# Schedule of the selector sums on the tensor engine, with part of the first dense layer moved into the round loop

A Trainium2 kernel in raw Bass, reviewed for correctness before it was run.

## The reference

~~~python
import numpy as np
import jax
import jax.numpy as jnp
def _softmax(x, axis=-1):
    return jax.nn.softmax(x, axis=axis)
def _gelu(x):
    return jax.nn.gelu(x, approximate=True)
def _silu(x):
    return jax.nn.silu(x)
def _sigmoid(x):
    return jax.nn.sigmoid(x)
def _layernorm(x, axis=-1, eps=1e-05):
    m = jnp.mean(x, axis=axis, keepdims=True)
    v = jnp.var(x, axis=axis, keepdims=True)
    return (x - m) / jnp.sqrt(v + eps)
def _scatter_add(tgt, idx, src, axis=0):
    return tgt.at[idx].add(src)
def _segment_sum(src, seg, n):
    return jax.ops.segment_sum(src, seg, n)
kernel_name = 'mk_dlrm_tower_d1_rec_r8_2623c5'
def setup_inputs(seed: int=0):
    np.random.seed(seed)
    _w = jnp.asarray
    def _rec_inputs():
        import jax
        import jax.numpy as jnp
        _tk = jax.random.key(seed)
        dense_ctx = jax.random.normal(jax.random.fold_in(_tk, 190), (512, 16), jnp.float32)
        ids = jnp.stack([jax.random.randint(jax.random.fold_in(_tk, 200 + f), (512,), 0, v, jnp.int32) for f, v in enumerate([125000, 12500, 1000, 1000, 1000, 125000, 1250, 12500, 1250, 12500, 12500, 125000, 1000, 12500, 1250, 12500, 1250, 1000, 1250, 1250, 1250, 1250, 1250, 1250, 1000, 1250, 12500, 1000, 1000, 1000, 1250, 1250, 1000, 1000, 1000, 1000, 1000, 1000, 1250, 1250])], axis=1)
        tbl_0 = 0.05 * jax.random.normal(jax.random.fold_in(_tk, 500 + 0), (125000, 64), jnp.float32)
        tbl_1 = 0.05 * jax.random.normal(jax.random.fold_in(_tk, 500 + 1), (12500, 64), jnp.float32)
        tbl_2 = 0.05 * jax.random.normal(jax.random.fold_in(_tk, 500 + 2), (1000, 64), jnp.float32)
        tbl_3 = 0.05 * jax.random.normal(jax.random.fold_in(_tk, 500 + 3), (1000, 64), jnp.float32)
        tbl_4 = 0.05 * jax.random.normal(jax.random.fold_in(_tk, 500 + 4), (1000, 64), jnp.float32)
        tbl_5 = 0.05 * jax.random.normal(jax.random.fold_in(_tk, 500 + 5), (125000, 64), jnp.float32)
        tbl_6 = 0.05 * jax.random.normal(jax.random.fold_in(_tk, 500 + 6), (1250, 64), jnp.float32)
        tbl_7 = 0.05 * jax.random.normal(jax.random.fold_in(_tk, 500 + 7), (12500, 64), jnp.float32)
        tbl_8 = 0.05 * jax.random.normal(jax.random.fold_in(_tk, 500 + 8), (1250, 64), jnp.float32)
        tbl_9 = 0.05 * jax.random.normal(jax.random.fold_in(_tk, 500 + 9), (12500, 64), jnp.float32)
        tbl_10 = 0.05 * jax.random.normal(jax.random.fold_in(_tk, 500 + 10), (12500, 64), jnp.float32)
        tbl_11 = 0.05 * jax.random.normal(jax.random.fold_in(_tk, 500 + 11), (125000, 64), jnp.float32)
        tbl_12 = 0.05 * jax.random.normal(jax.random.fold_in(_tk, 500 + 12), (1000, 64), jnp.float32)
        tbl_13 = 0.05 * jax.random.normal(jax.random.fold_in(_tk, 500 + 13), (12500, 64), jnp.float32)
        tbl_14 = 0.05 * jax.random.normal(jax.random.fold_in(_tk, 500 + 14), (1250, 64), jnp.float32)
        tbl_15 = 0.05 * jax.random.normal(jax.random.fold_in(_tk, 500 + 15), (12500, 64), jnp.float32)
        tbl_16 = 0.05 * jax.random.normal(jax.random.fold_in(_tk, 500 + 16), (1250, 64), jnp.float32)
        tbl_17 = 0.05 * jax.random.normal(jax.random.fold_in(_tk, 500 + 17), (1000, 64), jnp.float32)
        tbl_18 = 0.05 * jax.random.normal(jax.random.fold_in(_tk, 500 + 18), (1250, 64), jnp.float32)
        tbl_19 = 0.05 * jax.random.normal(jax.random.fold_in(_tk, 500 + 19), (1250, 64), jnp.float32)
        tbl_20 = 0.05 * jax.random.normal(jax.random.fold_in(_tk, 500 + 20), (1250, 64), jnp.float32)
        tbl_21 = 0.05 * jax.random.normal(jax.random.fold_in(_tk, 500 + 21), (1250, 64), jnp.float32)
        tbl_22 = 0.05 * jax.random.normal(jax.random.fold_in(_tk, 500 + 22), (1250, 64), jnp.float32)
        tbl_23 = 0.05 * jax.random.normal(jax.random.fold_in(_tk, 500 + 23), (1250, 64), jnp.float32)
        tbl_24 = 0.05 * jax.random.normal(jax.random.fold_in(_tk, 500 + 24), (1000, 64), jnp.float32)
        tbl_25 = 0.05 * jax.random.normal(jax.random.fold_in(_tk, 500 + 25), (1250, 64), jnp.float32)
        tbl_26 = 0.05 * jax.random.normal(jax.random.fold_in(_tk, 500 + 26), (12500, 64), jnp.float32)
        tbl_27 = 0.05 * jax.random.normal(jax.random.fold_in(_tk, 500 + 27), (1000, 64), jnp.float32)
        tbl_28 = 0.05 * jax.random.normal(jax.random.fold_in(_tk, 500 + 28), (1000, 64), jnp.float32)
        tbl_29 = 0.05 * jax.random.normal(jax.random.fold_in(_tk, 500 + 29), (1000, 64), jnp.float32)
        tbl_30 = 0.05 * jax.random.normal(jax.random.fold_in(_tk, 500 + 30), (1250, 64), jnp.float32)
        tbl_31 = 0.05 * jax.random.normal(jax.random.fold_in(_tk, 500 + 31), (1250, 64), jnp.float32)
        tbl_32 = 0.05 * jax.random.normal(jax.random.fold_in(_tk, 500 + 32), (1000, 64), jnp.float32)
        tbl_33 = 0.05 * jax.random.normal(jax.random.fold_in(_tk, 500 + 33), (1000, 64), jnp.float32)
        tbl_34 = 0.05 * jax.random.normal(jax.random.fold_in(_tk, 500 + 34), (1000, 64), jnp.float32)
        tbl_35 = 0.05 * jax.random.normal(jax.random.fold_in(_tk, 500 + 35), (1000, 64), jnp.float32)
        tbl_36 = 0.05 * jax.random.normal(jax.random.fold_in(_tk, 500 + 36), (1000, 64), jnp.float32)
        tbl_37 = 0.05 * jax.random.normal(jax.random.fold_in(_tk, 500 + 37), (1000, 64), jnp.float32)
        tbl_38 = 0.05 * jax.random.normal(jax.random.fold_in(_tk, 500 + 38), (1250, 64), jnp.float32)
        tbl_39 = 0.05 * jax.random.normal(jax.random.fold_in(_tk, 500 + 39), (1250, 64), jnp.float32)
        _rk = jax.random.fold_in(_tk, 7)
        W_top1 = 0.0354441 * jax.random.normal(jax.random.fold_in(_tk, 801), (796, 512), jnp.float32)
        W_top2 = 0.0441942 * jax.random.normal(jax.random.fold_in(_tk, 802), (512, 256), jnp.float32)
        W_top3 = 0.0625 * jax.random.normal(jax.random.fold_in(_tk, 803), (256, 1), jnp.float32)
        b_top1 = jnp.zeros((512,), jnp.float32)
        b_top2 = jnp.zeros((256,), jnp.float32)
        return (dense_ctx, ids, tbl_0, tbl_1, tbl_2, tbl_3, tbl_4, tbl_5, tbl_6, tbl_7, tbl_8, tbl_9, tbl_10, tbl_11, tbl_12, tbl_13, tbl_14, tbl_15, tbl_16, tbl_17, tbl_18, tbl_19, tbl_20, tbl_21, tbl_22, tbl_23, tbl_24, tbl_25, tbl_26, tbl_27, tbl_28, tbl_29, tbl_30, tbl_31, tbl_32, tbl_33, tbl_34, tbl_35, tbl_36, tbl_37, tbl_38, tbl_39, W_top1, b_top1, W_top2, b_top2, W_top3)
    dense_ctx, ids, tbl_0, tbl_1, tbl_2, tbl_3, tbl_4, tbl_5, tbl_6, tbl_7, tbl_8, tbl_9, tbl_10, tbl_11, tbl_12, tbl_13, tbl_14, tbl_15, tbl_16, tbl_17, tbl_18, tbl_19, tbl_20, tbl_21, tbl_22, tbl_23, tbl_24, tbl_25, tbl_26, tbl_27, tbl_28, tbl_29, tbl_30, tbl_31, tbl_32, tbl_33, tbl_34, tbl_35, tbl_36, tbl_37, tbl_38, tbl_39, W_top1, b_top1, W_top2, b_top2, W_top3 = _rec_inputs()
    def _L0_rec_setup():
        import jax, jax.numpy as jnp
        import numpy as np
        def _pair_indices(num_fields):
            i_idx, j_idx = np.triu_indices(num_fields, k=1)
            return (jnp.asarray(i_idx), jnp.asarray(j_idx))
        key = jax.random.key(seed)
        k1, k2 = jax.random.split(key)
        B, F, D = (256, 40, 64)
        P = F * (F - 1) // 2
        x = jax.random.normal(k1, (B, F, D), dtype=jnp.float32)
        W = jax.random.normal(k2, (P, D, D), dtype=jnp.float32) * (1.0 / np.sqrt(D))
        return {'x': x, 'W': W}
    _L0_rec_all = _L0_rec_setup()
    _L0_rec_in = {k: v for k, v in _L0_rec_all.items() if k in ('W',)}
    del _L0_rec_all
    return {'dense_ctx': dense_ctx, 'ids': ids, 'tbl_0': tbl_0, 'tbl_1': tbl_1, 'tbl_2': tbl_2, 'tbl_3': tbl_3, 'tbl_4': tbl_4, 'tbl_5': tbl_5, 'tbl_6': tbl_6, 'tbl_7': tbl_7, 'tbl_8': tbl_8, 'tbl_9': tbl_9, 'tbl_10': tbl_10, 'tbl_11': tbl_11, 'tbl_12': tbl_12, 'tbl_13': tbl_13, 'tbl_14': tbl_14, 'tbl_15': tbl_15, 'tbl_16': tbl_16, 'tbl_17': tbl_17, 'tbl_18': tbl_18, 'tbl_19': tbl_19, 'tbl_20': tbl_20, 'tbl_21': tbl_21, 'tbl_22': tbl_22, 'tbl_23': tbl_23, 'tbl_24': tbl_24, 'tbl_25': tbl_25, 'tbl_26': tbl_26, 'tbl_27': tbl_27, 'tbl_28': tbl_28, 'tbl_29': tbl_29, 'tbl_30': tbl_30, 'tbl_31': tbl_31, 'tbl_32': tbl_32, 'tbl_33': tbl_33, 'tbl_34': tbl_34, 'tbl_35': tbl_35, 'tbl_36': tbl_36, 'tbl_37': tbl_37, 'tbl_38': tbl_38, 'tbl_39': tbl_39, 'W_top1': W_top1, 'b_top1': b_top1, 'W_top2': W_top2, 'b_top2': b_top2, 'W_top3': W_top3, 'L0_rec_W': _L0_rec_in['W']}
def reference(dense_ctx, ids, tbl_0, tbl_1, tbl_2, tbl_3, tbl_4, tbl_5, tbl_6, tbl_7, tbl_8, tbl_9, tbl_10, tbl_11, tbl_12, tbl_13, tbl_14, tbl_15, tbl_16, tbl_17, tbl_18, tbl_19, tbl_20, tbl_21, tbl_22, tbl_23, tbl_24, tbl_25, tbl_26, tbl_27, tbl_28, tbl_29, tbl_30, tbl_31, tbl_32, tbl_33, tbl_34, tbl_35, tbl_36, tbl_37, tbl_38, tbl_39, W_top1, b_top1, W_top2, b_top2, W_top3, L0_rec_W):
    import jax
    import jax.numpy as jnp
    def _L0_rec_ref(x, W):
        import jax, jax.numpy as jnp
        import numpy as np
        def _pair_indices(num_fields):
            i_idx, j_idx = np.triu_indices(num_fields, k=1)
            return (jnp.asarray(i_idx), jnp.asarray(j_idx))
        B, F, D = x.shape
        i_idx, j_idx = _pair_indices(F)
        vi = x[:, i_idx, :]
        vj = x[:, j_idx, :]
        viW = jnp.einsum('bpd,pde->bpe', vi, W)
        out = jnp.einsum('bpe,bpe->bp', viW, vj)
        return out
    e = jnp.stack([tbl_0[ids[:, 0]], tbl_1[ids[:, 1]], tbl_2[ids[:, 2]], tbl_3[ids[:, 3]], tbl_4[ids[:, 4]], tbl_5[ids[:, 5]], tbl_6[ids[:, 6]], tbl_7[ids[:, 7]], tbl_8[ids[:, 8]], tbl_9[ids[:, 9]], tbl_10[ids[:, 10]], tbl_11[ids[:, 11]], tbl_12[ids[:, 12]], tbl_13[ids[:, 13]], tbl_14[ids[:, 14]], tbl_15[ids[:, 15]], tbl_16[ids[:, 16]], tbl_17[ids[:, 17]], tbl_18[ids[:, 18]], tbl_19[ids[:, 19]], tbl_20[ids[:, 20]], tbl_21[ids[:, 21]], tbl_22[ids[:, 22]], tbl_23[ids[:, 23]], tbl_24[ids[:, 24]], tbl_25[ids[:, 25]], tbl_26[ids[:, 26]], tbl_27[ids[:, 27]], tbl_28[ids[:, 28]], tbl_29[ids[:, 29]], tbl_30[ids[:, 30]], tbl_31[ids[:, 31]], tbl_32[ids[:, 32]], tbl_33[ids[:, 33]], tbl_34[ids[:, 34]], tbl_35[ids[:, 35]], tbl_36[ids[:, 36]], tbl_37[ids[:, 37]], tbl_38[ids[:, 38]], tbl_39[ids[:, 39]]], axis=1)
    z = _L0_rec_ref(e, L0_rec_W)
    z = z.reshape(z.shape[0], -1)
    h = jnp.concatenate([z, dense_ctx], axis=1)
    h = jnp.maximum(h @ W_top1 + b_top1, 0.0)
    h = jnp.maximum(h @ W_top2 + b_top2, 0.0)
    y = h @ W_top3
    return y
_drawn_inputs = setup_inputs
def setup_inputs(seed=0):
    import zlib
    import numpy as np
    out = dict(_drawn_inputs(seed))
    spreads = {'b_top1': (0.0, 0.1), 'b_top2': (0.0, 0.1)}
    factors = {}
    for name, (base, spread) in spreads.items():
        noise = np.random.default_rng([zlib.crc32(name.encode()), seed]).standard_normal(out[name].shape)
        drawn = base * np.exp(spread * noise) if base else spread * noise
        out[name] = jnp.asarray(drawn.astype(out[name].dtype))
    for name, factor in factors.items():
        out[name] = (out[name] * factor).astype(out[name].dtype)
    return out
~~~

## The kernel before

This version passed the check below.

~~~python
from contextlib import ExitStack
import concourse.bass as bass
from concourse import mybir
F32 = mybir.dt.float32
I32 = mybir.dt.int32
I16 = mybir.dt.int16
BF16 = mybir.dt.bfloat16
ALU = mybir.AluOpType
ACT = mybir.ActivationFunctionType
ROWS = 128
BANK = 512
FIELDS = 40
DIM = 64
BATCH = 512
DENSE = 16
CHUNKS = BATCH // ROWS
UNITS = FIELDS // 2
QUAD = 32
ROUND = 4
DUO_SLOTS = 3
PROD_ROUNDS = 4
PROD_SLOTS = PROD_ROUNDS * ROUND
LAG = 2
GATHER_SLOTS = 6
W_SLOTS = 8
PAIRED = 14
QUADS = (UNITS - PAIRED) // 2
BLOCK_ROUNDS = QUAD // 4
GATHER_LEAD = 2
FOLD_LEAD = 6
FOLDED = range(9, 20)
GATHERED_FIRST = 16
ROUND_GATHERS = [4] * 24
LATE_GATHERS = [1, 1, 2, 1, 1, 3, 1, 2, 1, 2, 1]
UNADDED = [29]
def pair_index(i, j):
    return i * FIELDS - i * (i + 1) // 2 + (j - i - 1)
HOT_FIELDS = [2, 3, 4, 12, 17, 24, 27, 28]
HOT_UNITS = len(HOT_FIELDS) // 2
LANES = 128
WARM_UP = 8
PARTS = 3
FIELD_ORDER = HOT_FIELDS + [f for f in range(FIELDS) if f not in HOT_FIELDS]
def fields_of(u):
    return FIELD_ORDER[2 * u], FIELD_ORDER[2 * u + 1]
class Plan:
    def __init__(self):
        pairs = []
        for u in range(PAIRED):
            pairs += [("pair", k, u) for k in range(u - u % 2)]
            if u % 4 == 3:
                pairs += self.mixed(u)
        full = len(pairs) // ROUND
        self.rounds = [pairs[i * ROUND:(i + 1) * ROUND] for i in range(full)]
        self.quad_start = []
        inside = pairs[full * ROUND:]
        for c in range(QUADS):
            u = PAIRED + 2 * c
            self.quad_start.append(len(self.rounds))
            if u % 4 == 2:
                inside += self.mixed(u + 1)
            if len(inside) == ROUND:
                self.rounds.append(inside)
                inside = []
            for k in range(0, u, 2):
                self.rounds.append([("low", k, c), ("low", k + 1, c), ("high", k, c), ("high", k + 1, c)])
        if inside:
            self.rounds.append(inside)
        assert all(len(r) == ROUND for r in self.rounds[:-1])
        self.duos = [d for r in self.rounds for d in r]
        self.blocks = -(-len(self.rounds) // BLOCK_ROUNDS)
        assert len(self.rounds) == BLOCK_ROUNDS * (self.blocks - 1) + 1 and ROUND * 4 + DENSE == QUAD
        self.gather_times()
        self.added = [r for r in range(self.quad_start[0], len(self.rounds)) if self.is_quad(r) and r not in UNADDED]
    def gather_times(self):
        parts = 2 * CHUNKS
        after = [0] * GATHERED_FIRST
        for r, count in enumerate(ROUND_GATHERS + LATE_GATHERS):
            after += [max(ROUND * r - 1, 1)] * count
        assert len(ROUND_GATHERS) == self.quad_start[0] + 1 and len(after) == parts * (UNITS - HOT_UNITS)
        self.gather_after = after
        for u in range(HOT_UNITS + GATHERED_FIRST // parts, UNITS):
            assert after[parts * (u + 1 - HOT_UNITS) - 1] + GATHER_LEAD <= self.transposed_at(u)
        for u in range(PAIRED, UNITS):
            assert self.transposed_at(u) // ROUND + 2 <= self.quad_start[(u - PAIRED) // 2]
    def mixed(self, u):
        return [(f"mix{n}", u - 3, u) for n in range(3)]
    def by_pe(self, u):
        return len([v for v in range(HOT_UNITS, u + 1) if v not in FOLDED])
    def is_quad(self, r):
        return self.rounds[r][0][0] == "low"
    def first_round(self, u):
        if u >= PAIRED:
            return self.quad_start[(u - PAIRED) // 2]
        return next(d for d, duo in enumerate(self.duos) if u in duo[1:]) // ROUND
    def transposed_at(self, u):
        if u <= HOT_UNITS:
            return 0
        if u >= FOLDED.start:
            lead = GATHER_LEAD if u < FOLDED.start + 3 else FOLD_LEAD
            gathered = self.gather_after[2 * CHUNKS * (u + 1 - HOT_UNITS) - 1] + lead
            return max(ROUND * -(-gathered // ROUND), self.transposed_at(u - 1) // ROUND * ROUND + ROUND)
        return next(d for d, duo in enumerate(self.duos) if u in duo[1:])
    def tile_pairs(self, d, half):
        kind, k, c = self.duos[d]
        if kind.startswith("mix"):
            row, columns = self.mixture(kind, k)[half]
            return tuple((fields_of(row)[half], fields_of(unit)[field], slice(0, DIM)) for unit, field in columns)
        i = fields_of(k)[half]
        if kind == "pair":
            return tuple((i, j, slice(0, DIM)) for j in fields_of(c))
        part = slice(0, DIM // 2) if kind == "low" else slice(DIM // 2, DIM)
        u = PAIRED + 2 * c
        return tuple((i, j, part) for j in fields_of(u) + fields_of(u + 1))
    def mixture(self, kind, k):
        m = k + 2
        return {
            "mix0": ((k, ((k + 1, 0), (k + 1, 1))), (m, ((m + 1, 0), (m + 1, 1)))),
            "mix1": ((m, ((m, 1), (m + 1, 1))), (k, ((k, 0), (k + 1, 0)))),
            "mix2": ((m + 1, ((m, 0), (m + 1, 1))), (k + 1, ((k, 1), (k + 1, 0)))),
        }[kind]
    def place(self, d, half):
        r, n = divmod(d, ROUND)
        row = 4 * (r % BLOCK_ROUNDS)
        if not self.is_quad(r):
            row += 2 * (n // 2)
        return r // BLOCK_ROUNDS, 2 * (n % 2) + half, row
def dlrm_tower(nc, ids, hot_ids, lane_rows, tables, w1_in, w2_in, head_in, dense_in, w_in, identity, selector, out):
    plan = Plan()
    NBLK = plan.blocks
    H1 = w1_in.shape[2]
    H2 = w2_in.shape[2]
    M1, M2 = H1 // ROWS, H2 // ROWS
    with ExitStack() as ctx:
        def sb(name, shape, dt=F32):
            return ctx.enter_context(nc.sbuf_tensor(name, shape, dt))
        def psum(name, shape):
            return ctx.enter_context(nc.psum_tensor(name, shape, F32))
        def sem(name):
            return ctx.enter_context(nc.semaphore(name))
        ids_sb = sb("ids_sb", [ROWS, CHUNKS, FIELDS], I32)
        ident = sb("ident", [ROWS, ROWS])
        select = sb("select", [ROWS, 2, 2 * QUAD])
        per_lane = lane_rows.shape[1]
        lane_rows_sb = sb("lane_rows_sb", [LANES, per_lane])
        gathered = sb("gathered", [ROWS, GATHER_SLOTS, CHUNKS, 2 * DIM])
        x = sb("x", [ROWS, UNITS, BATCH])
        x_mix = sb("x_mix", [ROWS, 4, BATCH])
        x_quad = sb("x_quad", [ROWS, 2 * QUADS, BATCH])
        x_fold = sb("x_fold", [ROWS, 2, CHUNKS, 2 * DIM])
        w = sb("w", [ROWS, W_SLOTS, ROUND, ROWS])
        prod = sb("prod", [ROWS, PROD_SLOTS, 2, BATCH])
        zT = sb("zT", [ROWS, NBLK, BATCH])
        last_z = sb("last_z", [ROWS, BATCH])
        zeros = last_z[:, :].bitcast(BF16)
        w1 = sb("w1", [ROWS, NBLK, H1])
        w2 = sb("w2", [ROWS, M1, H2])
        head = sb("head", [ROWS, M1 + M2 + M2 * QUAD])
        y_out = sb("y_out", [ROWS, BATCH // 4])
        hot = [prod[:, n // 2, n % 2, :].bitcast(BF16) for n in range(PROD_SLOTS)]
        hot += [x[:, u, :].bitcast(BF16) for u in range(HOT_UNITS, UNITS)]
        hot_tables = [prod[:, PROD_SLOTS - 1 - u, :, :] for u in range(HOT_UNITS)]
        hot_ids_sb = [prod[:, PROD_SLOTS - 1 - HOT_UNITS - u // 2, u % 2, :].bitcast(I16) for u in range(HOT_UNITS)]
        hot_rest = [x_quad[:, 2 * u:2 * u + 2, :] for u in range(QUADS)] + [zT[:, 0:2, :]]
        hot_last = [zT[:, 2 + u, :].bitcast(BF16) for u in range(HOT_UNITS)]
        assert HOT_UNITS * per_lane <= len(hot) and HOT_UNITS <= len(hot_rest) and 2 + HOT_UNITS < NBLK
        h1 = [prod[:, m // 2, m % 2, :] for m in range(M1)]
        h2 = [prod[:, M1 // 2 + m // 2, m % 2, :] for m in range(M2)]
        batch_halves = [slice(0, BATCH // 2), slice(BATCH // 2, BATCH)]
        b1, b2, w3 = head[:, 0:M1], head[:, M1:M1 + M2], head[:, M1 + M2:]
        y_ps = psum("y_ps", [ROWS, DUO_SLOTS, 2, BANK])
        z_ps = psum("z_ps", [ROWS, BANK])
        t_ps = psum("t_ps", [ROWS, BANK])
        hot_ps = [y_ps[:, 2, 0, :], y_ps[:, 2, 1, :], y_ps[:, 1, 0, :], t_ps[:, :]][4 - HOT_UNITS:]
        h1_ps = [t_ps[:, :], y_ps[:, 0, 0, :], y_ps[:, 0, 1, :], y_ps[:, 1, 0, :]]
        h2_ps = [[y_ps[:, 1, 1, :], y_ps[:, 2, 0, :]], h1_ps[0:2]]
        out_ps = y_ps[:, 2, 1, 0:BATCH // 4]
        first_ps = z_ps
        assert M1 == len(h1_ps) and M2 == len(h2_ps[0])
        ids_loaded = sem("ids_loaded")
        ident_loaded = sem("ident_loaded")
        select_loaded = sem("select_loaded")
        head_loaded = sem("head_loaded")
        w1_loaded = sem("w1_loaded")
        dense_loaded = sem("dense_loaded")
        first_half_loaded = sem("first_half_loaded")
        lane_rows_loaded = sem("lane_rows_loaded")
        hot_ids_loaded = [sem(f"hot_ids_loaded{u}") for u in range(HOT_UNITS)]
        hot_tables_loaded = [sem(f"hot_tables_loaded{u}") for u in range(HOT_UNITS)]
        zeros_ready = sem("zeros_ready")
        hot_ready = sem("hot_ready")
        rest_ready = sem("rest_ready")
        last_ready = sem("last_ready")
        hot_picked = sem("hot_picked")
        w_loaded = [sem(f"w_loaded{s}") for s in range(W_SLOTS)]
        unit_gathered = [sem(f"unit_gathered{s}") for s in range(GATHER_SLOTS)]
        unit_transposed = sem("unit_transposed")
        unit_folded = sem("unit_folded")
        x_ready = sem("x_ready")
        quad_ready = sem("quad_ready")
        mix_ready = sem("mix_ready")
        y_ready = sem("y_ready")
        prod_ready = sem("prod_ready")
        added = sem("added")
        accumulated = [sem(f"accumulated{n}") for n in range(PROD_ROUNDS)]
        summed = sem("summed")
        z_saved = sem("z_saved")
        last_copied = sem("last_copied")
        h1_summed = sem("h1_summed")
        h1_ready = sem("h1_ready")
        h2_summed = sem("h2_summed")
        h2_ready = sem("h2_ready")
        out_summed = sem("out_summed")
        out_ready = sem("out_ready")
        out_stored = sem("out_stored")
        block = ctx.enter_context(nc.Block())
        def upper(numbers):
            return numbers.bitcast(BF16)[:, :, 1::2]
        def copy_last(engine, m):
            for q in range(4):
                at = m * QUAD + ROUND * q
                engine.dma_start(zT[at:at + ROUND, NBLK - 1, :],
                                 last_z[q * QUAD:q * QUAD + ROUND, :]).then_inc(last_copied, 16)
        @block.sync
        def _(sp):
            for u in range(HOT_UNITS):
                sp.dma_start(hot_ids_sb[u],
                             hot_ids[u:u + 1, :].broadcast_to([LANES, 2 * BATCH])).then_inc(hot_ids_loaded[u], 16)
                if u == 0:
                    sp.wait_ge(hot_ids_loaded[0], 16)
            sp.dma_start(ident[:, :], identity).then_inc(ident_loaded, 16)
            for r in range(len(plan.rounds)):
                slot = r % W_SLOTS
                if r == 0:
                    sp.wait_ge(x_ready, 1)
                if r >= W_SLOTS:
                    sp.wait_ge(y_ready, ROUND * (r - W_SLOTS + 1))
                duos = len(plan.rounds[r])
                sp.dma_start(w[:, slot, 0:duos, :],
                             w_in[:, ROUND * r:ROUND * r + duos, :]).then_inc(w_loaded[slot], 16)
            sp.wait_ge(z_saved, NBLK)
            for m in range(M1 // 2):
                copy_last(sp, m)
            sp.wait_ge(out_ready, 1)
            sp.dma_start(out.rearrange("(q b) o -> q (b o)", q=4), y_out[0:ROWS:QUAD, :]).then_inc(out_stored, 16)
            sp.wait_ge(out_stored, 16)
        @block.gpsimd
        def _(pool):
            pool.wait_ge(ids_loaded, 16)
            def gather(g):
                u, part = divmod(g, 2 * CHUNKS)
                s, c = divmod(part, CHUNKS)
                f = fields_of(u)[s]
                slot = u % GATHER_SLOTS
                if part == 0 and u >= HOT_UNITS + GATHER_SLOTS:
                    pool.wait_ge(x_ready, u - GATHER_SLOTS + 1)
                if plan.gather_after[g - first]:
                    pool.wait_ge(prod_ready, plan.gather_after[g - first])
                nc.gpsimd.indirect_dma_start(
                    gathered[:, slot, c, s * DIM:(s + 1) * DIM], None, tables[f][:, :],
                    bass.IndirectOffsetOnAxis(ap=ids_sb[:, c, f:f + 1], axis=0),
                ).then_inc(unit_gathered[slot], 16)
            first = 2 * CHUNKS * HOT_UNITS
            done = 0
            def gather_up_to(products):
                start = done
                end = start
                while end < len(plan.gather_after) and plan.gather_after[end] < products:
                    gather(first + end)
                    end += 1
                return end
            for r in range(len(plan.rounds)):
                if r in plan.added:
                    done = gather_up_to(ROUND * r + ROUND - 1)
                    nth = plan.added.index(r)
                    low = ROUND * r % PROD_SLOTS
                    pool.wait_ge(prod_ready, ROUND * r + 3)
                    if nth >= PROD_ROUNDS:
                        pool.wait_ge(accumulated[nth % PROD_ROUNDS], 16 * (nth // PROD_ROUNDS))
                    nc.gpsimd.dma_start(prod[:, low, :, :], prod[:, low + 2, :, :],
                                        accum_op=ALU.add).then_inc(accumulated[nth % PROD_ROUNDS], 16)
                    done = gather_up_to(ROUND * r + ROUND)
                    pool.wait_ge(prod_ready, ROUND * r + 4)
                    nc.gpsimd.tensor_tensor(prod[:, low + 1, :, :], prod[:, low + 1, :, :], prod[:, low + 3, :, :],
                                            ALU.add).then_inc(added, 1)
                else:
                    done = gather_up_to(ROUND * r + ROUND)
        @block.scalar
        def _(act):
            act.dma_start(lane_rows_sb[:, :], lane_rows).then_inc(lane_rows_loaded, 16)
            act.dma_start(ids_sb[:, :, :], ids).then_inc(ids_loaded, 16)
            half = per_lane // 2 * DIM
            for s, f in enumerate(fields_of(0)):
                act.dma_start(hot_tables[0][:, s, :half], tables[f][:, :half]).then_inc(first_half_loaded, 16)
            for s, f in enumerate(fields_of(0)):
                act.dma_start(hot_tables[0][:, s, half:], tables[f][:, half:]).then_inc(hot_tables_loaded[0], 16)
            act.wait_ge(hot_ids_loaded[0], 16)
            for u in range(1, HOT_UNITS):
                for s, f in enumerate(fields_of(u)):
                    act.dma_start(hot_tables[u][:, s, :], tables[f]).then_inc(hot_tables_loaded[u], 16)
            act.dma_start(select[:, :, :], selector).then_inc(select_loaded, 16)
            act.dma_start(head[:, :], head_in).then_inc(head_loaded, 16)
            for m in range(M1):
                act.dma_start(zT[(m + 1) * QUAD - DENSE:(m + 1) * QUAD, NBLK - 1, :],
                              dense_in).then_inc(dense_loaded, 16)
            def save_x(u):
                if u < HOT_UNITS:
                    act.wait_ge(hot_picked, u + 1)
                    nc.scalar.copy(x[:, u, :], hot_ps[u]).then_inc(x_ready, 1)
                elif u not in FOLDED:
                    act.wait_ge(unit_transposed, plan.by_pe(u))
                    bank = first_ps if u == HOT_UNITS else t_ps
                    nc.scalar.copy(x[:, u, :], bank[:, :]).then_inc(x_ready, 1)
                else:
                    act.wait_ge(unit_folded, u - FOLDED.start + 1)
                    for e in range(ROWS // QUAD):
                        for b in range(ROWS // QUAD):
                            to = x[e * QUAD:(e + 1) * QUAD, u, :].rearrange("e (c b) -> e c b", c=CHUNKS)
                            last = nc.scalar.copy(to[:, :, b * QUAD:(b + 1) * QUAD],
                                                  x_fold[b * QUAD:(b + 1) * QUAD, u % 2, :, e * QUAD:(e + 1) * QUAD])
                    last.then_inc(x_ready, 1)
                if u >= PAIRED:
                    act.wait_ge(x_ready, u + 1)
                    for s in range(2):
                        for h in range(2):
                            n = 2 * (u % 2) + s
                            last = nc.scalar.copy(x_quad[n * QUAD:(n + 1) * QUAD, u - PAIRED - u % 2 + h, :],
                                                  x[s * DIM + h * QUAD:s * DIM + (h + 1) * QUAD, u, :])
                    last.then_inc(quad_ready, 1)
            def save_mixture(k):
                if k:
                    before = next(d for d, duo in enumerate(plan.duos) if duo[0] == "mix2" and duo[1] == k - 4)
                    act.wait_ge(prod_ready, before + 1)
                act.wait_ge(x_ready, k + 4)
                for n, kind in enumerate(("mix1", "mix2")):
                    for half, (_, columns) in enumerate(plan.mixture(kind, k)):
                        for side, (unit, field) in enumerate(columns):
                            copied = nc.scalar.copy(x_mix[side * DIM:(side + 1) * DIM, 2 * n + half, :],
                                                    x[field * DIM:(field + 1) * DIM, unit, :])
                copied.then_inc(mix_ready, 1)
            def save_z(b):
                act.wait_ge(summed, BLOCK_ROUNDS * (b + 1))
                nc.scalar.copy(zT[:, b, :], z_ps[:, :]).then_inc(z_saved, 1)
            for r in range(len(plan.rounds)):
                for d in range(ROUND * r, ROUND * r + len(plan.rounds[r])):
                    for u in range(UNITS):
                        if plan.transposed_at(u) == d:
                            save_x(u)
                            if u % 4 == 3:
                                save_mixture(u - 3)
                if r == 12:
                    act.dma_start(w1[:, :, :], w1_in).then_inc(w1_loaded, 16)
                    act.dma_start(w2[:, :, :], w2_in).then_inc(w1_loaded, 16)
                if (r - LAG) % BLOCK_ROUNDS == BLOCK_ROUNDS - 1 and r >= LAG:
                    save_z((r - LAG) // BLOCK_ROUNDS)
            if (len(plan.rounds) - LAG) // BLOCK_ROUNDS < NBLK - 1:
                save_z(NBLK - 2)
            act.wait_ge(summed, len(plan.rounds))
            nc.scalar.copy(last_z[:, :], z_ps[:, :]).then_inc(z_saved, 1)
            act.wait_ge(z_saved, NBLK)
            for m in range(M1 // 2, M1):
                copy_last(act, m)
            act.wait_ge(head_loaded, 16)
            for m in range(M1):
                act.wait_ge(h1_summed, m + 1)
                nc.scalar.activation(h1[m], h1_ps[m], ACT.Relu, bias=b1[:, m:m + 1]).then_inc(h1_ready, 1)
            for n, part in enumerate(batch_halves):
                for m in range(M2):
                    act.wait_ge(h2_summed, M2 * n + m + 1)
                    nc.scalar.activation(h2[m][:, part], h2_ps[n][m][:, part], ACT.Relu,
                                         bias=b2[:, m:m + 1]).then_inc(h2_ready, 1)
            act.wait_ge(out_summed, 2)
            nc.scalar.copy(y_out[:, :], out_ps).then_inc(out_ready, 1)
        @block.vector
        def _(dve):
            def one_hot(u, chunks):
                dve.wait_ge(hot_ids_loaded[u], 16)
                for q in chunks:
                    nc.vector.tensor_scalar(hot[per_lane * u + q], hot_ids_sb[u], lane_rows_sb[:, q:q + 1], None,
                                            ALU.is_equal).then_inc(hot_ready, 1)
            half = per_lane // 2
            def split_rest(u, columns):
                nc.vector.tensor_tensor(hot_rest[u][:, :, columns], hot_tables[u][:, :, columns],
                                        upper(hot_tables[u])[:, :, columns], ALU.subtract).then_inc(rest_ready, 1)
            def split_last(u, columns):
                nc.vector.tensor_tensor(hot_last[u].rearrange("p (s n) -> p s n", s=2)[:, :, columns],
                                        hot_rest[u][:, :, columns], upper(hot_rest[u])[:, :, columns],
                                        ALU.subtract).then_inc(last_ready, 1)
            nc.vector.memset(zeros[:, :], 0.0).then_inc(zeros_ready, 1)
            dve.wait_ge(lane_rows_loaded, 16)
            every = list(range(per_lane))
            lower_half, upper_half = slice(0, half * DIM), slice(half * DIM, per_lane * DIM)
            one_hot(0, every[:half])
            dve.wait_ge(first_half_loaded, 32)
            split_rest(0, lower_half)
            dve.wait_ge(hot_tables_loaded[0], 32)
            split_rest(0, upper_half)
            one_hot(0, every[half:])
            dve.wait_ge(rest_ready, 1)
            split_last(0, lower_half)
            dve.wait_ge(rest_ready, 2)
            split_last(0, upper_half)
            for u in range(1, HOT_UNITS):
                early = 3 if u == 1 else 0
                one_hot(u, every[:early])
                dve.wait_ge(hot_tables_loaded[u], 32)
                split_rest(u, slice(0, per_lane * DIM))
                one_hot(u, every[early:])
                dve.wait_ge(rest_ready, u + 2)
                split_last(u, slice(0, per_lane * DIM))
            def fold_unit(u):
                turn = (u - HOT_UNITS) // GATHER_SLOTS + 1
                dve.wait_ge(unit_gathered[u % GATHER_SLOTS], 16 * 2 * CHUNKS * turn)
                dve.wait_ge(x_ready, u - 1)
                nc.vector.transpose(x_fold[:, u % 2, :, :],
                                    gathered[:, u % GATHER_SLOTS, :, :]).then_inc(unit_folded, 1)
            have = {"x": 0, "quads": 0}
            for d, (kind, k, c) in enumerate(plan.duos):
                r = d // ROUND
                for u in FOLDED:
                    if plan.transposed_at(u) == d:
                        fold_unit(u)
                if kind in ("low", "high"):
                    if c >= have["quads"]:
                        have["quads"] = c + 1
                        dve.wait_ge(quad_ready, 2 * have["quads"])
                    n = 2 * c if kind == "low" else 2 * c + 1
                    factor = x_quad[:, n:n + 1, :].broadcast_to([ROWS, 2, BATCH])
                else:
                    if c >= have["x"]:
                        have["x"] = c + 1
                        dve.wait_ge(x_ready, have["x"])
                    if kind == "pair":
                        factor = x[:, c:c + 1, :].broadcast_to([ROWS, 2, BATCH])
                    elif kind == "mix0":
                        factor = x[:, k + 1:k + 4:2, :]
                    else:
                        dve.wait_ge(mix_ready, k // 4 + 1)
                        n = 0 if kind == "mix1" else 2
                        factor = x_mix[:, n:n + 2, :]
                dve.wait_ge(y_ready, d + 1)
                if d % ROUND == 0 and r >= PROD_ROUNDS:
                    dve.wait_ge(summed, r - PROD_ROUNDS + 1)
                nc.vector.tensor_tensor(prod[:, d % PROD_SLOTS, :, :], y_ps[:, d % DUO_SLOTS, :, :], factor,
                                        ALU.mult).then_inc(prod_ready, 1)
        @block.tensor
        def _(pe):
            def pick_rows(u, q, part):
                for s in range(2):
                    if part == PARTS - 1:
                        at = s * per_lane * DIM + q * DIM
                        weights = hot_last[u][:, at:at + DIM]
                    else:
                        weights = upper((hot_tables[u], hot_rest[u])[part])[:, s, q * DIM:(q + 1) * DIM]
                    last = nc.tensor.matmul(hot_ps[u][s * DIM:(s + 1) * DIM, :], weights,
                                            hot[per_lane * u + q][:, s * BATCH:(s + 1) * BATCH],
                                            start=q == 0 and part == 0,
                                            stop=q == per_lane - 1 and part == PARTS - 1)
                return last
            def warm_up():
                pe.wait_ge(zeros_ready, 1)
                for _ in range(WARM_UP):
                    nc.tensor.matmul(y_ps[:, 0, 0, :], zeros[:, 0:ROWS], zeros[:, 0:BANK], start=True, stop=True)
            def pick_first():
                half = per_lane // 2
                pe.wait_ge(first_half_loaded, 32)
                for q in range(half):
                    pe.wait_ge(hot_ready, q + 1)
                    pick_rows(0, q, 0)
                pe.wait_ge(rest_ready, 1)
                for q in range(half):
                    pick_rows(0, q, 1)
                pe.wait_ge(hot_tables_loaded[0], 32)
                pe.wait_ge(rest_ready, 2)
                for q in range(half, per_lane):
                    pe.wait_ge(hot_ready, q + 1)
                    pick_rows(0, q, 0)
                    pick_rows(0, q, 1)
                pe.wait_ge(last_ready, 1)
                for q in range(half):
                    pick_rows(0, q, 2)
                pe.wait_ge(last_ready, 2)
                for q in range(half, per_lane):
                    last = pick_rows(0, q, 2)
                last.then_inc(hot_picked, 1)
            def pick_unit(u):
                early = 3 if u == 1 else 0
                pe.wait_ge(hot_tables_loaded[u], 32)
                for q in range(early):
                    pe.wait_ge(hot_ready, per_lane * u + q + 1)
                    pick_rows(u, q, 0)
                pe.wait_ge(rest_ready, u + 2)
                for q in range(per_lane):
                    if q >= early:
                        pe.wait_ge(hot_ready, per_lane * u + q + 1)
                        pick_rows(u, q, 0)
                    pick_rows(u, q, 1)
                if u == HOT_UNITS - 1:
                    transpose_unit(HOT_UNITS)
                pe.wait_ge(last_ready, u + 2)
                for q in range(per_lane):
                    last = pick_rows(u, q, 2)
                last.then_inc(hot_picked, 1)
            def transpose_unit(u):
                turn = (u - HOT_UNITS) // GATHER_SLOTS + 1
                if u == HOT_UNITS:
                    pe.wait_ge(ident_loaded, 16)
                pe.wait_ge(unit_gathered[u % GATHER_SLOTS], 16 * 2 * CHUNKS * turn)
                if u == HOT_UNITS:
                    bank = first_ps
                else:
                    bank = t_ps
                    pe.wait_ge(x_ready, u)
                for c in range(CHUNKS):
                    last = nc.tensor.transpose(bank[:, c * ROWS:(c + 1) * ROWS],
                                               gathered[:, u % GATHER_SLOTS, c, :], ident[:, :])
                last.then_inc(unit_transposed, 1)
            have = {"x": 0}
            def interact(d):
                kind, k, c = plan.duos[d]
                r = d // ROUND
                if d % ROUND == 0:
                    pe.wait_ge(w_loaded[r % W_SLOTS], 16 * (r // W_SLOTS + 1))
                units = [row for row, _ in plan.mixture(kind, k)] if kind.startswith("mix") else [k, k]
                need = max(units) + 1
                if d == 1:
                    need = max(need, HOT_UNITS - 1)
                if need > have["x"]:
                    pe.wait_ge(x_ready, need)
                    have["x"] = need
                if d >= DUO_SLOTS:
                    pe.wait_ge(prod_ready, d - DUO_SLOTS + 1)
                for half in range(2):
                    rows = slice(half * DIM, half * DIM + DIM)
                    last = nc.tensor.matmul(y_ps[:, d % DUO_SLOTS, half, :], w[rows, r % W_SLOTS, d % ROUND, :],
                                            x[rows, units[half], :], start=True, stop=True)
                last.then_inc(y_ready, 1)
            def sum_round(r):
                b, _, row = plan.place(ROUND * r, 0)
                quad = plan.is_quad(r)
                if row == 0 and b:
                    pe.wait_ge(z_saved, b)
                closes = row == QUAD - 4 or r == len(plan.rounds) - 1
                if r in plan.added:
                    nth = plan.added.index(r)
                    pe.wait_ge(added, nth + 1)
                    pe.wait_ge(accumulated[nth % PROD_ROUNDS], 16 * (nth // PROD_ROUNDS + 1))
                    duos = range(ROUND * r, ROUND * r + 2)
                else:
                    duos = range(ROUND * r, ROUND * r + len(plan.rounds[r]))
                    pe.wait_ge(prod_ready, duos[-1] + 1)
                for d in duos:
                    for half in range(2):
                        _, q, row = plan.place(d, half)
                        last = nc.tensor.matmul(z_ps[q * QUAD:(q + 1) * QUAD, :],
                                                select[:, 1 if quad else 0, QUAD - row:2 * QUAD - row],
                                                prod[:, d % PROD_SLOTS, half, :],
                                                start=(r % BLOCK_ROUNDS == 0 and d < ROUND * r + 2),
                                                stop=closes and d >= duos[-1] - 1)
                last.then_inc(summed, 1)
            def layer1(m, blocks, first=False, last=False):
                for b in blocks:
                    rows = slice(m * QUAD, (m + 1) * QUAD) if b == NBLK - 1 else slice(0, ROWS)
                    done = nc.tensor.matmul(h1_ps[m], w1[rows, b, m * ROWS:(m + 1) * ROWS], zT[rows, b, :],
                                            start=first and b == blocks[0], stop=last and b == blocks[-1])
                return done
            warm_up()
            for r in range(len(plan.rounds)):
                for d in range(ROUND * r, ROUND * r + len(plan.rounds[r])):
                    for u in range(UNITS):
                        if plan.transposed_at(u) == d:
                            if u == 0:
                                pick_first()
                            elif u < HOT_UNITS:
                                pick_unit(u)
                            elif u > HOT_UNITS and u not in FOLDED:
                                transpose_unit(u)
                    interact(d)
                if r == LAG:
                    pe.wait_ge(select_loaded, 16)
                if r >= LAG:
                    sum_round(r - LAG)
            pe.wait_ge(w1_loaded, 32)
            full = list(range(NBLK - 1))
            pe.wait_ge(z_saved, NBLK - 2)
            layer1(0, full[:-1], first=True)
            sum_round(len(plan.rounds) - LAG)
            pe.wait_ge(prod_ready, ROUND * (len(plan.rounds) - 1) + 1)
            layer1(1, full[:1], first=True)
            sum_round(len(plan.rounds) - 1)
            pe.wait_ge(z_saved, NBLK - 1)
            layer1(0, full[-1:])
            layer1(1, full[1:])
            for m in range(2, M1 - 1):
                layer1(m, full, first=True)
            pe.wait_ge(dense_loaded, 16 * M1)
            pe.wait_ge(last_copied, 16 * 4 * M1)
            for m in range(M1 - 1):
                layer1(m, [NBLK - 1], last=True).then_inc(h1_summed, 1)
            layer1(M1 - 1, [NBLK - 1], first=True)
            layer1(M1 - 1, full, last=True).then_inc(h1_summed, 1)
            def layer2(n, m):
                for k in range(M1):
                    if n == 0 and m == 0:
                        pe.wait_ge(h1_ready, k + 1)
                    last = nc.tensor.matmul(h2_ps[n][m][:, batch_halves[n]], w2[:, k, m * ROWS:(m + 1) * ROWS],
                                            h1[k][:, batch_halves[n]], start=(k == 0), stop=(k == M1 - 1))
                last.then_inc(h2_summed, 1)
            def layer3(n):
                for k in range(M2):
                    pe.wait_ge(h2_ready, M2 * n + k + 1)
                    for q in (2 * n, 2 * n + 1):
                        last = nc.tensor.matmul(out_ps[q * QUAD:(q + 1) * QUAD, :], w3[:, k * QUAD:(k + 1) * QUAD],
                                                h2[k][:, q * ROWS:(q + 1) * ROWS],
                                                start=(k == 0), stop=(k == M2 - 1))
                last.then_inc(out_summed, 1)
            layer2(0, 0)
            layer2(0, 1)
            layer2(1, 0)
            pe.wait_ge(head_loaded, 16)
            layer3(0)
            layer2(1, 1)
            layer3(1)
def kernel(**inputs):
    import numpy as np
    import concourse.bacc as bacc
    from concourse.bass_utils import run_bass_kernel_spmd
    plan = Plan()
    identity = np.eye(ROWS, dtype=np.float32)
    selector = np.zeros((ROWS, 2, 2 * QUAD), np.float32)
    for e in range(ROWS):
        selector[e, 0, QUAD + e // DIM] = 1.0
        selector[e, 1, QUAD + e // QUAD] = 1.0
    W = np.asarray(inputs["L0_rec_W"])
    w_rows = np.zeros((ROWS, len(plan.duos), ROWS), np.float32)
    W_top1 = np.asarray(inputs["W_top1"])
    w1_rows = np.zeros((ROWS, plan.blocks, W_top1.shape[1]), np.float32)
    parts = [(m, slice(m * ROWS, (m + 1) * ROWS)) for m in range(W_top1.shape[1] // ROWS)]
    for d in range(len(plan.duos)):
        for half in range(2):
            b, q, row = plan.place(d, half)
            for side, pair in enumerate(plan.tile_pairs(d, half)):
                i, j, part = pair
                p = pair_index(min(i, j), max(i, j))
                n = part.stop - part.start
                w_rows[half * DIM:(half + 1) * DIM, d, side * n:(side + 1) * n] = (W[p] if i < j else W[p].T)[:, part]
                if b < plan.blocks - 1:
                    w1_rows[q * QUAD + row + side, b] = W_top1[p]
                else:
                    for m, columns in parts:
                        w1_rows[m * QUAD + ROUND * q + row + side, b, columns] = W_top1[p, columns]
    pairs = FIELDS * (FIELDS - 1) // 2
    for m, columns in parts:
        w1_rows[(m + 1) * QUAD - DENSE:(m + 1) * QUAD, plan.blocks - 1, columns] = W_top1[pairs:, columns]
    def by_rows(a):
        a = np.asarray(a)
        return a.reshape(-1, ROWS, a.shape[-1] if a.ndim > 1 else 1).transpose(1, 0, 2)
    w2_rows = by_rows(inputs["W_top2"])
    w3_rows = np.zeros((ROWS, w2_rows.shape[2] // ROWS, QUAD), np.float32)
    w3_rows[:, :, 0] = by_rows(inputs["W_top3"])[:, :, 0]
    head = np.concatenate([by_rows(inputs[n])[:, :, 0] for n in ("b_top1", "b_top2")]
                          + [w3_rows.reshape(ROWS, -1)], axis=1)
    nc = bacc.Bacc("TRN2", target_bir_lowering=False, num_devices=1)
    arrays = {}
    def given(name, array):
        array = np.ascontiguousarray(array)
        arrays[name] = array
        return nc.dram_tensor(name, array.shape, mybir.dt.from_np(array.dtype), kind="ExternalInput").ap()
    hot_rows = inputs[f"tbl_{HOT_FIELDS[0]}"].shape[0]
    per_lane = -(-hot_rows // LANES)
    lane_rows = np.arange(LANES * per_lane, dtype=np.float32).reshape(LANES, -1)
    hot_ids = np.ascontiguousarray(np.asarray(inputs["ids"])[:, HOT_FIELDS].T).view(np.int16)[:, ::2]
    hot_ids = hot_ids.reshape(HOT_UNITS, 2 * BATCH)
    assert LANES * per_lane < 2 ** 15
    def table(f):
        rows = np.asarray(inputs[f"tbl_{f}"])
        if f in HOT_FIELDS:
            rows = np.concatenate([rows, np.zeros((LANES * per_lane - len(rows), DIM), np.float32)])
            rows = rows.reshape(LANES, per_lane * DIM)
        return given(f"in_tbl_{f}", rows)
    tables = [table(f) for f in range(FIELDS)]
    ids = given("ids_rows", np.asarray(inputs["ids"]).reshape(CHUNKS, ROWS, FIELDS).transpose(1, 0, 2))
    out = nc.dram_tensor("out_0", (BATCH, 1), F32, kind="ExternalOutput").ap()
    dlrm_tower(nc, ids, given("hot_ids", hot_ids), given("lane_rows", lane_rows), tables, given("w1_rows", w1_rows), given("w2_rows", w2_rows), given("head_rows", head),
               given("dense_rows", np.asarray(inputs["dense_ctx"]).T), given("w_rows", w_rows),
               given("identity", identity), given("selector", selector), out)
    r = run_bass_kernel_spmd(nc, [arrays], core_ids=[0])
    return r.results[0]["out_0"]
~~~

## The change

The change sums each of the first 24 rounds one round after its matmuls instead of two, and keeps the lag of two for the quad rounds, whose products also pass through GpSimd and an accumulating DMA. `sums_after` maps each loop round to the round to be summed, and the scalar engine uses the same map to decide when to save a finished block of `z_ps`. The switch from one lag to the other leaves one loop round without a sum, and the tensor engine uses it to start layer 1 on block 0. Shorter waits for block saves and less layer-1 work in the tail should reduce the total time.

~~~diff
--- before.py
+++ after.py
@@ -20,8 +20,9 @@
 DUO_SLOTS = 3
 PROD_ROUNDS = 4
 PROD_SLOTS = PROD_ROUNDS * ROUND
 LAG = 2
+EARLY_LAG = 1
 GATHER_SLOTS = 6
 W_SLOTS = 8
 PAIRED = 14
 QUADS = (UNITS - PAIRED) // 2
@@ -71,8 +72,13 @@
         self.blocks = -(-len(self.rounds) // BLOCK_ROUNDS)
         assert len(self.rounds) == BLOCK_ROUNDS * (self.blocks - 1) + 1 and ROUND * 4 + DENSE == QUAD
         self.gather_times()
         self.added = [r for r in range(self.quad_start[0], len(self.rounds)) if self.is_quad(r) and r not in UNADDED]
+    def sums_after(self, r):
+        quads = self.quad_start[0] + 1
+        if EARLY_LAG <= r < quads + EARLY_LAG:
+            return r - EARLY_LAG
+        return r - LAG if r >= quads + LAG else None
     def gather_times(self):
         parts = 2 * CHUNKS
         after = [0] * GATHERED_FIRST
         for r, count in enumerate(ROUND_GATHERS + LATE_GATHERS):
@@ -350,10 +356,11 @@
                                 save_mixture(u - 3)
                 if r == 12:
                     act.dma_start(w1[:, :, :], w1_in).then_inc(w1_loaded, 16)
                     act.dma_start(w2[:, :, :], w2_in).then_inc(w1_loaded, 16)
-                if (r - LAG) % BLOCK_ROUNDS == BLOCK_ROUNDS - 1 and r >= LAG:
-                    save_z((r - LAG) // BLOCK_ROUNDS)
+                summed_now = plan.sums_after(r)
+                if summed_now is not None and summed_now % BLOCK_ROUNDS == BLOCK_ROUNDS - 1:
+                    save_z(summed_now // BLOCK_ROUNDS)
             if (len(plan.rounds) - LAG) // BLOCK_ROUNDS < NBLK - 1:
                 save_z(NBLK - 2)
             act.wait_ge(summed, len(plan.rounds))
             nc.scalar.copy(last_z[:, :], z_ps[:, :]).then_inc(z_saved, 1)
@@ -563,8 +570,9 @@
                     rows = slice(m * QUAD, (m + 1) * QUAD) if b == NBLK - 1 else slice(0, ROWS)
                     done = nc.tensor.matmul(h1_ps[m], w1[rows, b, m * ROWS:(m + 1) * ROWS], zT[rows, b, :],
                                             start=first and b == blocks[0], stop=last and b == blocks[-1])
                 return done
+            early_blocks = 1
             warm_up()
             for r in range(len(plan.rounds)):
                 for d in range(ROUND * r, ROUND * r + len(plan.rounds[r])):
                     for u in range(UNITS):
@@ -575,16 +583,19 @@
                                 pick_unit(u)
                             elif u > HOT_UNITS and u not in FOLDED:
                                 transpose_unit(u)
                     interact(d)
-                if r == LAG:
+                if r == EARLY_LAG:
                     pe.wait_ge(select_loaded, 16)
-                if r >= LAG:
-                    sum_round(r - LAG)
-            pe.wait_ge(w1_loaded, 32)
+                if plan.sums_after(r) is not None:
+                    sum_round(plan.sums_after(r))
+                elif r >= EARLY_LAG:
+                    pe.wait_ge(w1_loaded, 32)
+                    pe.wait_ge(z_saved, early_blocks)
+                    layer1(0, range(early_blocks), first=True)
             full = list(range(NBLK - 1))
             pe.wait_ge(z_saved, NBLK - 2)
-            layer1(0, full[:-1], first=True)
+            layer1(0, full[early_blocks:-1])
             sum_round(len(plan.rounds) - LAG)
             pe.wait_ge(prod_ready, ROUND * (len(plan.rounds) - 1) + 1)
             layer1(1, full[:1], first=True)
             sum_round(len(plan.rounds) - 1)
~~~

## The check

The check is the build for the chip, then a run in the instruction-level simulator with its race detector on. The run must end, and the outputs must be finite and agree with the reference within bounds. The ways it can end:

A. it passes
B. a data race: two accesses to the same memory (SBUF, PSUM or DRAM) that nothing orders, a PSUM bank conflict among them
C. a semaphore race: a wait that different increments can meet, or an increment or clear that is not ordered with a wait and can change what the wait sees
D. deadlock or hang: instructions wait on each other for ever, whether the build finds the cycle, the simulator stops, or the run times out
E. NaN or inf turns up in an output or on the way
F. wrong values: finite, but they differ from the reference by more than the check allows
G. a read of memory that was never written or still holds another tile's data, or an access out of bounds
H. the build refuses the kernel: no space, an operand or instruction that the hardware rules do not allow, or a check of the builder such as low-precision accumulation
I. the chip stops the program with an error

## The review, before the run

**Plan numbers.** There are 96 pair and mix duos before the quads. `quad_start` is [23, 31, 39], there are 49 rounds, and `NBLK` is 7. In `sums_after`, `quads` is 24.

- r = 1..24 sums rounds 0..23.
- r = 25 gives None.
- r = 26..48 sums rounds 24..46.
- The tail sums 47 and 48.

Each round is summed once, in order. Safe.

**`save_z`.** It fires at r = 8, 16, 24, 33 and 41 for blocks 0 to 4. The tail call `save_z(NBLK - 2)` does block 5, since 47 // 8 = 5 < 6. `z_saved` reaches 7. At r = 8 the scalar engine waits for `summed` 8, which follows PE's round 8 matmuls. These need only units saved in rounds up to 8, so there is no cycle. Safe.

**`prod` reuse.** DVE waits `summed, r - PROD_ROUNDS + 1`. The early sums come sooner and the quad sums are unchanged. Safe.

**Early layer 1.** At r = 25 PE waits `w1_loaded` 32 (issued at scalar round 12) and `z_saved` 1.
- The target `h1_ps[0]` is `t_ps`. Its last earlier reader is `save_x(8)`, because units 9 and up are folded.
- PE has waited for `x_ready` 16 by the mix duos of round 23.
- `start` is set only on block 0. Later calls cover `full[1:-1]`, `full[-1:]` and block 6, and nothing else writes that bank in between. Safe.

**`select`.** Its wait moved to r == 1 with the first sum. Safe.

**`z_ps` at the first sum.** `first_ps = z_ps`, so this bank also holds the transpose of unit 4, made inside `pick_unit(3)`. The scalar engine reads it in `save_x(4)` through `nc.scalar.copy(x[:, u, :], bank[:, :])`, which raises `x_ready` to 5. `sum_round(0)` overwrites the same bank with `start=True`. Its only bank guard is `if row == 0 and b: pe.wait_ge(z_saved, b)`, and b is 0, so the order has to come from an earlier PE wait.

The duo order is:
- d 0–1: column unit 2
- d 2–3: column unit 3
- d 4–6: mixes of units 0–3
- d 7–10: column unit 4
- d 11: column unit 5

Before the change, `sum_round(0)` followed d = 11. PE had then run `transpose_unit(5)`, whose `pe.wait_ge(x_ready, u)` is a wait for 5. `interact(10)` had also waited for `prod_ready` 8, and product 7 itself needs `x_ready` 5.

After the change, `sum_round(0)` runs after d = 7. PE's waits up to there are:
- `x_ready`: 1 at d = 0, 3 at d = 1, and 4 at d = 6 (mix2 uses row unit 3). At d = 7 the duo is ("pair", 0, 4), whose row unit is 0, so the need is 1.
- `prod_ready`: `interact(7)` waits for 5, i.e. products 0..4, and `sum_round(0)` waits for 4. Those products make DVE wait for `x_ready` 4 at most.

Nothing gives `x_ready` 5. The weight DMA waits only for `x_ready` 1, and `select_loaded` is a DMA issued before any save.

The overlap is plausible in time as well. Units 0 to 4 are all saved at d = 0, but `save_mixture(0)` runs between `save_x(3)` and `save_x(4)`. That puts eight ScalarE copies between `x_ready` 4 and the read of `z_ps`, while PE needs only a few more products to reach the sum.

So a PE write and a ScalarE read of one bank, all 128 partitions, are unordered. The Trainium skill's page "PSUM — Partial Sum Buffer" says two engines on one bank and quadrant at once raise a collision error. If the sum lands first, unit 4 also gets wrong values. The race detector should report this before any output is compared. A `pe.wait_ge(x_ready, HOT_UNITS + 1)` before the first sum would close it.

**Numerics, shapes.** Layer-1 accumulation order is unchanged. `range(early_blocks)` supports `[0]` and `[-1]`. No new allocations.

Least trusted place: `sum_round(0)` at r = 1 writing `z_ps`.

A 4%, B 89%, C 1%, D 1%, E 0.5%, F 3%, G 1%, H 0.3%, I 0.2%

Forecast: B.

## The result

The version failed with a data race.

~~~text
PsumBankConflict: PSUM bank conflict (core 0): PE WRITE(z_ps) and the earlier Activation READ(z_ps) both use PSUM bank 6, partitions 0-31, and nothing orders them: the earlier instruction is Activation instruction #31 and engine PE is only synchronized with Activation instructions through #22. Two engines may not access one 2048-byte PSUM bank within the same 32-partition quadrant at the same time, reads included and whether or not their bytes overlap (here partitions 0-127 on Activation and 0-31 on PE): the bank is one single-ported RAM per partition and the hardware does not arbitrate. On trn2 the NEFF runs to completion and NRT reports TRAINIUM_NC_ERROR_TYPE_PSUM_COLLISION (NRT_EXEC_COMPLETED_WITH_ERR, code 1004), a colliding read can return corrupted data and a colliding Activation or DVE write is mostly dropped; measured for every pairing of a PE write, an Activation read or write and a DVE read or write in one block, clean across quadrants and across banks. Order the two with a semaphore wait, or put them on different banks. (neuron-cc's scheduler fences such pairs, in a pass concourse does not run; Tile serializes the accesses to each PSUM bank.)
Prior Instruction I-820 : ACT TensorCopy wait:S[unit_transposed]>=1 out=[dt.float32@x_set+2048:[[10240, 128], [1, 512]]] in=[dt.float32@z_ps_set:[[512, 128], [1, 512]]]  update:S[x_ready]++1
Current Instruction I-1973 :  PE Matmult wait:S[prod_ready]>=4 out=[dt.float32@z_ps_set:[[512, 32], [1, 512]]] in=[dt.float32@prod_set:[[16384, 128], [1, 512]], dt.float32@select_set+32:[[128, 128], [1, 32]]] start_tensor_calc=True stop_tensor_calc=False tile_size=(128, 32) tile_position=(0, 0) 
~~~

## The repair

A later version passed the same check. Against the failing version:

~~~diff
--- before.py
+++ after.py
@@ -586,6 +586,7 @@
                     interact(d)
                 if r == EARLY_LAG:
                     pe.wait_ge(select_loaded, 16)
+                    pe.wait_ge(x_ready, HOT_UNITS + 1)
                 if plan.sums_after(r) is not None:
                     sum_round(plan.sums_after(r))
                 elif r >= EARLY_LAG:
~~~

## Why

**What shares the bank.** `first_ps = z_ps`, so this PSUM bank has two uses. Early in the kernel, `pick_unit(3)` calls `transpose_unit(HOT_UNITS)`, which transposes unit 4 into it. The scalar engine moves the result out in `save_x(4)`: `nc.scalar.copy(x[:, u, :], bank[:, :]).then_inc(x_ready, 1)`. That is the fifth increment of `x_ready`. Later, `sum_round` accumulates the products in the same bank.

**What orders them.** `sum_round` guards the bank only with `if row == 0 and b: pe.wait_ge(z_saved, b)`. For round 0, b is 0, so this does nothing. The copy of unit 4 signals its end by raising `x_ready` to 5, and no earlier signal of the scalar engine covers it, so PE must already have waited for that, directly or through another engine, before the first sum.

**Before the change.** `sum_round(0)` ran at r == 2, after duo 11. The duos run: column unit 2 at d 0–1, unit 3 at d 2–3, mixes at d 4–6, unit 4 at d 7–10, unit 5 from d 11. At d = 11 PE called `transpose_unit(5)`, whose `pe.wait_ge(x_ready, u)` waits for 5. In addition, `interact(10)` waited for `prod_ready` 8, and DVE makes product 7 only after `x_ready` 5. Waits written for other purposes protected the bank.

**After the change.** `sums_after(1)` is 0, so `sum_round(0)` runs after duo 7. By then PE has waited for `x_ready` 4 (mix2 at d = 6 uses row unit 3). Duo 7 uses row unit 0 and asks for no more. Its `prod_ready` waits are 5 in `interact(7)` and 4 in the sum, which cover products 0 to 4, and these need `x_ready` 4 at most. The fifth increment is not covered.

**The message agrees.** The matmul named waits `prod_ready>=4`, writes 32 partitions of `z_ps`, and starts a group, as the first matmul of `sum_round(0)` does. The Activation instruction named waits `unit_transposed>=1` and reads `z_ps`.

The numbers can be counted out if DMAs and copies are numbered from 1. There are 18 DMAs before the first save (1 + 1 + 2 + 2 + 6 + 1 + 1 + 4). `save_x(0)` to `save_x(3)` are then 19 to 22, the eight copies of `save_mixture(0)` are 23 to 30, and `save_x(4)` is 31. PE is synchronized through #22, which is `x_ready` 4, and the unordered read is #31.

**The repair.** The one added line, `pe.wait_ge(x_ready, HOT_UNITS + 1)`, stands under `if r == EARLY_LAG`, ahead of `sum_round(0)` in PE's program. It waits for exactly the increment attached to the copy of unit 4. Only `save_x(4)` and the later block saves read this bank on the scalar engine, and the block saves have their own guard from block 1 on, so every later sum is covered too.

This is a cure: the write now follows the completed read. It brings no cycle, because unit 4's transpose and the fourth `hot_picked` increment, which `save_x(3)` waits for, both precede duo 0 in PE's order, and the scalar engine needs nothing later from PE to reach the copy. The later version passed.

The rest of the first change stands unaltered in the repaired version: the two lags, the `save_z` mapping and the early `layer1` on block 0. The shorter lag is what moved `sum_round(0)` ahead of the waits that had protected the bank; with the added wait it is ordered. The `save_z` mapping and the early `layer1` had no part in this failure.

**Not settled.** The report shows a missing order. It does not show whether the two accesses overlapped in time, or whether the failing version's output was wrong.

## On a chip

Yes, it could do harm: the hardware does not arbitrate two engines on one PSUM bank and quadrant, so a run where they overlap can end with a collision error and may give unit 4 corrupted columns. This rests on the tool message and the Trainium skill's page "PSUM — Partial Sum Buffer". Whether they would overlap in time on a chip is not shown.

## The review in hindsight

The review chose B and named the two instructions that the tool then reported. The deciding step was to treat `first_ps = z_ps` as a second user of the bank and ask what PE had waited for at the new place of `sum_round(0)`. It listed the `x_ready` waits (1, 3, 4), followed `prod_ready` through DVE's own waits, and found: "Nothing gives `x_ready` 5."

It also worked out why the old schedule was safe: `transpose_unit(5)` and `interact(10)` both came before the sum. The tool's "only synchronized with Activation instructions through #22" fits the `x_ready` 4 that the review derived. The wait it proposed, `pe.wait_ge(x_ready, HOT_UNITS + 1)`, is the line the repair added.

## What to carry to other kernels

When an instruction moves earlier on one engine, list the waits that engine has made by the new place, and carry each through the engines that feed it. A wait made for another purpose may have been the only thing that ordered two uses of a buffer. Look for every alias of a PSUM bank, and check a guard's first trip: a condition such as `row == 0 and b` skips block 0, where an earlier, different user of the bank may still be reading.
